# A change to a kernel

A Trainium2 kernel in raw Bass. Each change is traced through the code before it is run; then its result is given, and at the end why.

## The inputs

From the reference program:

~~~python
kernel_name = 'mk_decoder_preln_d2_seqx_r4_5f9f77'
~~~

The reference program's inputs, by name, type and shape:

~~~text
x: float32 [8, 112, 512]
ctx_2048: float32 [8, 375, 512]
mask_BxS2_ik0: int32 [8, 375]
mask_BxS2_bk0: bool [8, 375]
L0_attn_wq: float32 [512, 512]
L0_attn_bq: float32 [512]
L0_attn_wk: float32 [512, 512]
L0_attn_bk: float32 [512]
L0_attn_wv: float32 [512, 512]
L0_attn_bv: float32 [512]
L0_attn_wo: float32 [512, 512]
L0_attn_bo: float32 [512]
L0_xattn_Wq: float32 [512, 512]
L0_xattn_bq: float32 [512]
L0_xattn_Wk: float32 [512, 512]
L0_xattn_bk: float32 [512]
L0_xattn_Wv: float32 [512, 512]
L0_xattn_bv: float32 [512]
L0_xattn_Wo: float32 [512, 512]
L0_xattn_bo: float32 [512]
L0_xattn_ln_gamma: float32 [512]
L0_xattn_ln_beta: float32 [512]
L0_xattn_residual_scale: float32 []
L0_ffn_ln1_w: float32 [512]
L0_ffn_ln2_w: float32 [512]
L0_ffn_Wq: float32 [512, 4096]
L0_ffn_Wk: float32 [512, 512]
L0_ffn_Wv: float32 [512, 512]
L0_ffn_Wo: float32 [4096, 512]
L0_ffn_Wr: float32 [512, 32]
L0_ffn_expert_bias: float32 [32]
L0_ffn_Wg: float32 [32, 512, 256]
L0_ffn_Wu: float32 [32, 512, 256]
L0_ffn_Wd: float32 [32, 256, 512]
L0_ffn_Wsg: float32 [512, 256]
L0_ffn_Wsu: float32 [512, 256]
L0_ffn_Wsd: float32 [256, 512]
L1_attn_Wq: float32 [512, 512]
L1_attn_Wk: float32 [512, 512]
L1_attn_Wv: float32 [512, 512]
L1_attn_Wo: float32 [512, 512]
L1_attn_learnable_bias: float32 [32, 256]
L1_attn_softmax_offset: float32 [32]
L1_xattn_norm_w: float32 [512]
L1_xattn_wq: float32 [512, 512]
L1_xattn_wk: float32 [512, 512]
L1_xattn_wv: float32 [512, 512]
L1_xattn_wo: float32 [512, 512]
L1_xattn_wg: float32 [512, 512]
L1_ffn_w_gate: float32 [2048, 512]
L1_ffn_w_up: float32 [2048, 512]
L1_ffn_w_down: float32 [512, 2048]
~~~

## The kernel

This version passes the check below. Parts that the changes do not touch are left out, as marked.

~~~python
import math
from collections import namedtuple
from contextlib import ExitStack, contextmanager
import numpy as np
import concourse.bass as bass
from concourse import mybir
F32 = mybir.dt.float32
F32R = mybir.dt.float32r
BF16 = mybir.dt.bfloat16
I32 = mybir.dt.int32
U8 = mybir.dt.uint8
ALU = mybir.AluOpType
ACT = mybir.ActivationFunctionType
AX_X = mybir.AxisListType.X
P = 128
B, S, D = 8, 112, 512
KC = D // P
T = B * S
NH = 2
HB = B // NH
HT = T // NH
S2 = 375
CK = 3
# ... lines 24 to 27 left out
E_MOE, TOPK, EI = 32, 8, 256
# ... lines 29 to 36 left out
NR = 4
# ... lines 38 to 41 left out
NT = T // P
ROWS_AT = SBUF_TOP - 4 * NT * D
# ... lines 44 to 46 left out
HR = D + E_MOE
EW = 2 * KC * EI + NC * D
FFN = 2048
NG = 4
GQ = 8
# ... lines 52 to 73 left out
NROW = _at
NROW0 = 6 * D
def tiles_of(half):
    return -(-(half + 1) * HT // P)
def tile(k):
    return slice(k * P, (k + 1) * P)
def ring_parts(b):
    at, left = b * S % RT, S
# ... lines 82 to 84 left out
        at, left = (at + now) % RT, left - now
# ... lines 86 to 88 left out
def semaphores(nc, name):
    taken = []
    def sem(n):
        taken.append(nc.alloc_semaphore(f"{name}_{n}"))
# ... lines 93 to 96 left out
class Early:
    def __init__(self, srcs, raws, his, los, reuses=False, arrived=None):
        self.srcs, self.raws, self.his, self.los, self.reuses = srcs, raws, his, los, reuses
        self.arrived = arrived
# ... lines 101 to 106 left out
    def split_high(self, act, loaded, hi_done):
        act.wait_ge(loaded, 16 * len(self.raws))
        for raw, hi in zip(self.raws, self.his):
            act.activation(hi, raw, ACT.Copy).then_inc(hi_done, 1)
    def split_one_low(self, dve, n, hi_done, lo_done):
        dve.wait_ge(hi_done, n + 1)
        dve.tensor_tensor(self.los[n], self.raws[n], self.his[n].bitcast(F32), ALU.subtract).then_inc(lo_done, 1)
    def split_low(self, pool, hi_done, lo_done):
        for n, (raw, hi, lo) in enumerate(zip(self.raws, self.his, self.los)):
            pool.wait_ge(hi_done, n + 1)
# ... lines 117 to 124 stand in the diff
        self.front = ready or NT
        self.y = rows
        self.h = keep if kind == "ln_rms" else rows
        self.mv, self.var, self.rstd, self.ssq, self.ms, self.rrms = g.norm
        self.ahead, self.first = (), None
        (self.stats_done, self.aggr_done, self.var_done, self.rstd_done, self.h_done, self.ssq_done, self.ms_done,
         self.rrms_done, self.y_done, self.tr_done, self.hi_done, self.lo_done, self.early_in, self.early_hi,
         self.early_lo) = map(sem, ("stats", "aggr", "var", "rstd", "h", "ssq", "ms", "rrms", "y", "tr", "hi", "lo",
# ... lines 133 to 137 left out
    def load_ahead(self, sp):
        for dst, src in self.loads:
            sp.dma_start(dst, src).then_inc(self.arrived, 16)
# ... lines 141 to 147 left out
    def roots(self, pool, b):
# ... lines 149 to 152 left out
        if self.kind == "ln_rms":
# ... lines 154 to 158 left out
            pool.tensor_scalar(ms, ssq, self.eps2, None, ALU.add).then_inc(self.ms_done, 1)
            pool.wait_ge(self.ms_done, b + 1)
            pool.tensor_tensor(rrms, ms, power, ALU.pow).then_inc(self.rrms_done, 1)
    def rows(self, dve, b):
        dve.wait_ge(self.rstd_done, b + 1)
        dve.tensor_scalar(self.h[:, b, :], self.src[:, b, :], self.mv[:, b, 0:1], self.rstd[:, b:b + 1],
                          ALU.subtract, ALU.mult).then_inc(self.h_done, 1)
        if self.kind == "ln_rms":
            dve.wait_ge(self.rrms_done, b + 1)
# ... lines 168 to 173 stand in the diff
                sp.dma_start(dst, src).then_inc(arrived, 16)
        if not self.arrived:
            self.early.load(sp, self.early_in)
        for dst, src, arrived in self.ahead:
            sp.dma_start(dst, src).then_inc(arrived, 16)
    def low(self, dve, b):
        g = self.g
        dve.wait_ge(self.hi_done, b + 1)
        dve.tensor_tensor(g.hT_lo[:, :, tile(b)], g.bank[b][:, :].rearrange("p (k s) -> p k s", k=KC),
                          g.hT_hi[:, :, tile(b)].bitcast(F32), ALU.subtract).then_inc(self.lo_done, 1)
    def vector(self, dve):
        g, src, mv, rstd, h = self.g, self.src, self.mv, self.rstd, self.h
        if self.ready:
            for b in range(self.ready, NT):
# ... lines 188 to 194 stand in the diff
                self.low(dve, b)
            for b in range(self.ready, NT):
                self.rows(dve, b)
                self.low(dve, b)
# ... lines 199 to 211 left out
        for b in range(NT):
            dve.tensor_scalar(h[:, b, :], src[:, b, :], mv[:, b, 0:1], rstd[:, b:b + 1],
                              ALU.subtract, ALU.mult).then_inc(self.h_done, 1)
        for b in range(NT):
            self.low(dve, b)
    def gpsimd(self, pool):
# ... lines 218 to 224 left out
        pool.tensor_tensor(self.rstd[:, :], self.var[:, :], self.g.const("power"), ALU.pow).then_inc(self.rstd_done, 1)
        self.early.split_low(pool, self.early_hi, self.early_lo)
    def scalar(self, act):
        g = self.g
        def transposed_high(b):
            act.wait_ge(self.tr_done, b + 1)
            act.activation(g.hT_hi[:, :, tile(b)], g.bank[b][:, :].rearrange("p (k s) -> p k s", k=KC),
                           ACT.Copy).then_inc(self.hi_done, 1)
        if self.arrived:
            pieces = len(self.early.raws)
            act.wait_ge(self.arrived, 16 * pieces)
# ... lines 236 to 242 stand in the diff
        self.early.split_high(act, self.early_in, self.early_hi)
        for b in range(2, NT):
            transposed_high(b)
    def transposes(self, pe, at, to):
# ... lines 247 to 253 stand in the diff
            t.then_inc(self.tr_done, 1)
def mm3(pe, out, w_hi, w_lo, x_hi, x_lo, first, last):
# ... lines 256 to 258 left out
def project(nc, g, norm, name, w_dram, M, out, weights, bias=None, scale=None, rope=None, value=None, also=None,
            early=None, meanwhile=None, parts=None, spill=None, needs=None,
            halve=None, attend=None):
    with ExitStack() as ctx:
        def sb(n, shape, dt=F32):
            return ctx.enter_context(nc.sbuf_tensor(f"{name}_{n}", shape, dt))
# ... lines 265 to 273 left out
        hi_done, lo_done, mm_done, out_done = map(sem, ("hi", "lo", "mm", "out"))
# ... lines 275 to 465 left out
        def _(pe):
# ... lines 467 to 490 left out
            if value and not attend:
                pe.wait_ge(v_lo_done, 1)
                rows, count = (P, NT) if heads is None else (S, B)
# ... lines 494 to 505 left out
def self_attention(nc, g, block, sem, v_lo_done, out_done, all_out, halves_done, name, low, x, qT, kT, v, v_parts, heads, scale,
                   bias, wo_dram, tables_dram, v_bias=None, wo_bias=None, sink=None, bias_in=None, halves=None, q_even=None,
                   following=None):
    SG = heads // 16
    N = B * SG
# ... lines 511 to 514 left out
    at = [low]
    def sb(n, shape, dt=F32):
        made = nc.alloc_sbuf_tensor_at(f"{name}_{n}", shape, dt, offset=at[0])
        at[0] = (at[0] + 4 * math.prod(shape[1:]) + 31) // 32 * 32
# ... lines 519 to 534 left out
     r_done, oT_done, y_done, add_done, bo_done, sink_set) = map(sem, (
         "wo_in", "q", "s", "sr", "top", "sub", "exp", "t", "pT", "pv", "few", "rT", "r", "oT", "y", "add", "bo",
         "sink_set"))
# ... lines 538 to 560 left out
    def _(pool):
        def subtract(n, j):
# ... lines 563 to 702 left out
    def _(pe):
# ... lines 704 to 719 left out
        def turn(n, j):
            pe.wait_ge(exp_done, 4 * n + j + 1)
            if n == 0 and j < 2:
                pe.wait_ge(v_done, j + 1)
            elif 4 * n + j >= 2:
                pe.wait_ge(pT_done, 4 * n + j - 1)
            if n and j == 0 and batch_before(n - 1) is not None:
                pe.wait_ge(v_done, batch_before(n - 1) + 1)
            for r in range(4):
                t = pe.transpose(ps_t[j % 2][0:NK, r * S:(r + 1) * S], p_rows[:, n % 2, j, r, :],
                                 g.const("ident")[0:S, 0:S])
            t.then_inc(t_done, 1)
        def values(n):
            b = n // SG
            pe.wait_ge(pT_done, 4 * n + 4)
            pe.wait_ge(v_done, max(b + 1, EARLY))
            if n % SG == 0 and b:
                pe.wait_ge(oT_done, b)
            for r, (c, i) in enumerate(rounds(n)):
                for j in range(4):
                    at = HD * ((4 * c + j) * SG + i)
                    o = pe.matmul(ps_o[head_rows(j), c * S:(c + 1) * S], v[:, b % RV, at:at + HD], pT[0:S, j, r, :],
                                  start=(i == 0), stop=(i == SG - 1))
            if n % SG == 0 and b >= 2:
                pe.wait_ge(add_done, b - 1)
            for r, (c, i) in enumerate(rounds(n)):
                for j in range(4):
                    h = SG * c + i
                    o = pe.matmul(ps_y[head_rows(j), 0:S], one_of[0:NK, h, :], pT[:, j, r, :],
                                  start=(h == 0), stop=(h == 4 * SG - 1))
            o.then_inc(pv_done, 1)
# ... lines 751 to 798 left out
def cross_attention(nc, g, name, x, qT, ctx_dram, context, w_hi, w_lo, wo_dram, kind, k_bias=None, v_bias=None,
                    mask_cols=None, mask_row=None, gate=None, norm=None, following=None):
    H, HD = 16, 32
    UN = KC + CK
    clip = kind == "clip"
    with ExitStack() as ctx:
        def sb(n, shape, dt=F32):
            return ctx.enter_context(nc.sbuf_tensor(f"{name}_{n}", shape, dt))
# ... lines 807 to 819 left out
        if clip:
# ... lines 821 to 828 left out
            clip_done, beta_done, st_done, mv_done, var_done, rstd_done, sc_done = map(
                sem, ("clip", "beta", "st", "mv", "var", "rstd", "sc"))
# ... lines 831 to 839 left out
        ps_s, ps_kv, ps_o, ps_y = g.bank[0:4], g.bank[4:6], g.bank[6], g.bank[7]
        assert nc.sbuf_base <= (ROWS_AT if clip else GATE_AT - 4 * EW), (name, nc.sbuf_base, ROWS_AT if clip else GATE_AT - 4 * EW)
        block = ctx.enter_context(nc.Block())
        @block.sync
        def _(sp):
            sp.dma_start(wo[:, :, :], wo_dram).then_inc(wo_in, 16)
            for b in range(1, B):
# ... lines 847 to 852 stand in the diff
            def split_low(b):
                pool.wait_ge(c_hi_done, b)
                pool.tensor_tensor(c_lo[b % 2][:, :, :], c_raw[:, :, :], c_hi[b % 2][:, :, :].bitcast(F32),
                                   ALU.subtract).then_inc(c_lo_done, 1)
            def root(b):
                pool.wait_ge(var_done, b + 1)
                pool.tensor_tensor(rstd[:, :], var[:, :], g.const("power")[:, 0:1], ALU.pow).then_inc(rstd_done, 1)
# ... lines 860 to 898 left out
        def _(act):
            def split_high(b):
                act.wait_ge(c_in, 16 * b)
                if b >= 2:
                    act.wait_ge(kv_mm, UN * (b - 1))
                act.activation(c_hi[b % 2][:, :, :], c_raw[:, :, :], ACT.Copy).then_inc(c_hi_done, 1)
# ... lines 905 to 917 left out
            for b in range(B):
                for h in range(H):
# ... lines 920 to 925 stand in the diff
                n = UN * b + m
                if b >= B:
                    return
                dve.wait_ge(kv_mm, n + 1)
                if m < KC:
                    if k_bias is not None:
                        dve.tensor_scalar(kT[:, b % 2, m, :], ps_kv[n % 2][:, 0:S2P], k_bias[:, m:m + 1], None,
                                          ALU.add).then_inc(kv_done, 1)
                    else:
                        dve.tensor_copy(kT[:, b % 2, m, :], ps_kv[n % 2][:, 0:S2P]).then_inc(kv_done, 1)
                    return
                c = m - KC
                if clip:
                    dve.tensor_tensor(v[:, b % 2, c, :], ps_kv[n % 2][0:CW, :], v_bias, ALU.add).then_inc(kv_done, 1)
                else:
                    dve.tensor_scalar(v[:, b % 2, c, :], ps_kv[n % 2][0:CW, :], mask_cols[:, b * CK + c:b * CK + c + 1],
                                      None, ALU.mult).then_inc(kv_done, 1)
# ... lines 943 to 971 left out
            def heads_out(b):
# ... lines 973 to 980 left out
                if (b + 1) * S > RT:
                    dve.wait_ge(y_done, -(-((b + 1) * S - RT) // P))
# ... lines 983 to 985 left out
            def rows_of(b):
                dve.wait_ge(y_done, b + 1)
# ... lines 988 to 992 left out
            def add(b):
                dve.wait_ge(rows_done, b + 1)
                if clip:
# ... lines 996 to 1000 left out
                    dve.scalar_tensor_tensor(scaled[:, :], y_rows[:, :], mv[:, 0:1], norm.gamma,
                                             ALU.subtract, ALU.mult).then_inc(sc_done, 1)
                else:
                    dve.tensor_tensor(x[:, b, :], x[:, b, :], y_rows[:, :], ALU.add).then_inc(add_done, 1)
            def finish(b):
# ... lines 1006 to 1012 left out
                following.row_stats(dve, b)
            def clip_batch(b):
                if b:
                    heads_out(b - 1)
                for j in range(4):
# ... lines 1018 to 1026 stand in the diff
                    finish(b - 2)
                keys_values(b + 1, 2)
                for j in range(8, 12):
                    clip_scores(b, j)
                if b >= 2:
# ... lines 1032 to 1045 stand in the diff
                for h in range(4):
                    top(b, h)
                keys_values(b + 1, 0)
                turned(b, 0)
                turned(b, 1)
                if b:
                    heads_out(b - 1)
# ... lines 1053 to 1058 stand in the diff
                    rows_of(b - 2)
                turned(b, 4)
                turned(b, 5)
                if b >= 2:
                    add(b - 2)
                    finish(b - 2)
# ... lines 1065 to 1070 stand in the diff
                    if b >= 2:
                        if c == 2:
                            following.moments(dve, b - 2)
                        else:
                            following.rows(dve, b - 2)
                    keys_values(b + 1, 2 * c - 1)
# ... lines 1077 to 1082 stand in the diff
                if clip:
                    clip_batch(b)
                else:
                    max_batch(b)
            if not clip:
                inverse(B - 1)
            heads_out(B - 1)
            if clip:
# ... lines 1091 to 1095 left out
        def _(pe):
            def project_part(b, at, to):
                if b >= B:
                    return
                for i in range(at, to):
                    m, k = i // KC, i % KC
                    n = UN * b + m
                    if k == 0:
                        if m == 0 and b:
                            pe.wait_ge(c_lo_done, b)
                        if n >= 2:
                            pe.wait_ge(kv_done, n - 1)
# ... lines 1108 to 1115 left out
                    if k == KC - 1:
                        y.then_inc(kv_mm, 1)
            def head_rows(j):
                return slice(HD * j, HD * (j + 1))
            def scores(b, c):
# ... lines 1121 to 1123 left out
                if c == 0:
                    pe.wait_ge(kv_done, UN * b + KC)
# ... lines 1126 to 1143 left out
            def turn(b, h):
                pe.wait_ge(exp_done, H * b + h + 1)
                for kc in range(CK):
                    t = pe.transpose(ps_s[h % 4][0:CW, kc * S:(kc + 1) * S], p_rows[:, h % 4, kc * CW:(kc + 1) * CW],
                                     g.const("ident")[0:S, 0:S])
                t.then_inc(t_done, 1)
            def values(b, c):
                if c == 0:
                    pe.wait_ge(kv_done, UN * (b + 1))
                    if b:
                        pe.wait_ge(oT_done, b)
                if clip:
                    pe.wait_ge(exp_done, H * b + 4 * c + 4)
                else:
                    pe.wait_ge(pT_done, H * b + 4 * c + 4)
                at = slice(c * S, (c + 1) * S)
                for kc in range(CK):
                    for j in range(4):
                        o = pe.matmul(ps_o[head_rows(j), at], v[:, b % 2, kc, HD * (4 * c + j):HD * (4 * c + j + 1)],
                                      pT[:, c % 2, j, kc, :], start=(kc == 0), stop=(kc == CK - 1))
                o.then_inc(pv_done, 1)
# ... lines 1165 to 1176 left out
            def spread(b):
# ... lines 1178 to 1182 left out
                for c in range(KC):
                    r = pe.matmul(ps_y[:, c * S:(c + 1) * S], r_wide[:, 4 * c:4 * c + 4, :], g.const("ident")[0:S, 0:S],
                                  start=True, stop=True)
                r.then_inc(rT_mm, 1)
            def out_rows(at):
                pe.wait_ge(oT_done, at + 2)
# ... lines 1189 to 1206 stand in the diff
                project_part(b + 1, 22, 28)
                sums(b, 2)
                values(b, 3)
                sums(b, 3)
            def max_batch(b):
                for c in range(KC):
# ... lines 1213 to 1219 left out
                        project_part(b + 1, at, at + 4)
                        at += 4
# ... lines 1222 to 1227 stand in the diff
                    turn(b, 4 * c + 3)
                    project_part(b + 1, at + 2, at + 4)
                    if c + 1 < KC:
                        scores(b, c + 1)
                    values(b, c)
            project_part(0, 0, UN * KC)
            pe.wait_ge(wo_in, 16)
            if not clip:
# ... lines 1236 to 1244 left out
def group_attention(nc, g, name, x2, q, kT, v_parts, weights, wq_dram, wo_dram, rope, causal, refill):
    N = NG * B
    UG = NH * GQ
    LEAD = 12
    DEEP = N - HB
# ... lines 1250 to 1252 left out
    with ExitStack() as ctx:
        def sb(n, shape, dt=F32):
            return ctx.enter_context(nc.sbuf_tensor(f"{name}_{n}", shape, dt))
# ... lines 1256 to 1274 left out
        (s_done, sr_done, top_done, sub_done, exp_done, den_done, r_done, pn_done, t_done, ph_done, pT_done, pv_done, oh_done, ol_done,
         y_done, add_done) = map(sem, (
# ... lines 1277 to 1345 left out
        def _(pool):
# ... lines 1347 to 1358 left out
            def subtract(n, u):
# ... lines 1360 to 1449 left out
        def _(dve):
# ... lines 1451 to 1489 left out
            def add(grp, k):
                o = NT * grp + k
                dve.wait_ge(y_done, o + 1)
                if grp:
                    dve.wait_ge(add_done, o - NT + 1)
                dve.tensor_tensor(x2[:, k, :], ps_y[o % 2][:, :], x2[:, k, :], ALU.add).then_inc(add_done, 1)
# ... lines 1496 to 1498 left out
            def heads_low(n, u):
                grp, b = divmod(n, B)
                dve.wait_ge(oh_done, 2 * n + u + 1)
                for k, to, at in parts_of(b):
                    place = (NT * grp + k) % 2
                    o = dve.tensor_tensor(oT_lo[:, place, 4 * u:4 * u + 4, to], heads(ps_o[u])[:, :, at],
                                          oT_hi[:, place, 4 * u:4 * u + 4, to].bitcast(F32), ALU.subtract)
                o.then_inc(ol_done, 1)
# ... lines 1507 to 1515 left out
            for n in range(N):
# ... lines 1517 to 1524 left out
                cosine(unit_a(n))
                put_q(unit_a(n))
# ... lines 1527 to 1539 stand in the diff
            def query(i):
                if not exists(i):
                    return
# ... lines 1543 to 1552 left out
            def scores(n):
# ... lines 1554 to 1556 left out
                for u in range(2):
                    if n == DEEP:
                        pe.wait_ge(cos_done, NG * UG)
# ... lines 1560 to 1565 left out
            def turn(n, u):
                pe.wait_ge(pn_done, 2 * n + u + 1)
                for j in range(4):
                    t = pe.transpose(score_bank(n, u)[0:S, j * S:(j + 1) * S], p_at(n, u)[:, j, :], g.const("ident")[0:S, 0:S])
                t.then_inc(t_done, 1)
            def values(n):
                grp, b = divmod(n, B)
                for u in range(2):
                    pe.wait_ge(pT_done, 2 * n + u + 1)
                    if n:
                        pe.wait_ge(ol_done, 2 * n - 1 + u)
                    at = slice(grp * P, (grp + 1) * P)
                    mm3(pe, ps_o[u][:, 0:W], v_parts[0](b)[:, at], v_parts[1](b)[:, at], pT_hi[:, u], pT_lo[:, u], True, True
                        ).then_inc(pv_done, 1)
            def out_rows(grp, k, at_head, to_head):
# ... lines 1581 to 1593 left out
                if to_head == GQ:
                    y.then_inc(y_done, 1)
            for i in range(GQ + 1):
                query(i)
            scores(0)
# ... lines 1599 to 1606 stand in the diff
                    tiles_now = [(grp, k, at, at + GQ // 2) for grp, k, _, _ in tiles_now for at in (0, GQ // 2)]
# ... lines 1608 to 1616 stand in the diff
    with ExitStack() as ctx:
        def sb(n, shape, dt=F32):
            return ctx.enter_context(nc.sbuf_tensor(f"{name}_{n}", shape, dt))
        sem = ctx.enter_context(semaphores(nc, name))
        front_at = (nc.sbuf_base + 31) // 32 * 32
        scT = sb("scT", [E_MOE, T])
# ... lines 1623 to 1646 left out
        before = sb("before", [P, P], BF16)
# ... lines 1648 to 1655 left out
        row = sb("row", [P, NT, TOPK])
# ... lines 1657 to 1678 left out
        rows = [sb(f"slot_rows{i}", [P, HR]) for i in range(NR - 1)]
# ... lines 1680 to 1708 left out
        (zero_set, c16_done, aggr_done, sq_done, ms_done, rrms_done, y_done, tr_done, hT_done, x_done) = map(sem, (
            "zero", "c16", "aggr", "sq", "ms", "rrms", "y", "tr", "hT", "x"))
# ... lines 1711 to 1726 left out
        def load_even(e, i, into, arrived):
            e.wait_ge(summed[i], 16 * pairs_in(0, NBLK))
            for h in range(LOADS):
                to = min(2 * h + 2, NT)
# ... lines 1731 to 2009 left out
            dve.tensor_copy(before[:, :], mconst("before")).then_inc(c16_done, 1)
            dve.tensor_copy(steps[:, :], mconst("steps")[0:E_MOE]).then_inc(c16_done, 1)
            dve.tensor_copy(id16[:, :], mconst("id")[0:E_MOE]).then_inc(c16_done, 1)
# ... lines 2013 to 2161 left out
                    t = pe.transpose(ps_n[b % 4][:, tile(k)], y[:, b, tile(k)], g.const("ident"))
# ... lines 2163 to 2248 left out
def experts(nc, g, norm, name, w_dram, E, acc, weights, shares_dram=None):
    U = NH * NC
    DT = NH * KC
    with ExitStack() as ctx:
        def sb(n, shape, dt=F32):
            return ctx.enter_context(nc.sbuf_tensor(f"{name}_{n}", shape, dt))
# ... lines 2255 to 2368 left out
        def _(pe):
# ... lines 2370 to 2389 left out
            def body(e, slot, first, last):
                if first:
                    pe.wait_ge(norm.early_lo, 2)
                    pe.wait_ge(norm.lo_done, tiles_of(0))
                pe.wait_ge(lo_done, NP_ * (e + 1))
# ... lines 2395 to 2401 left out
                if first:
                    pe.wait_ge(norm.lo_done, NT)
# ... lines 2404 to 2410 left out
def add_back(nc, g, name, x, acc, out):
    with semaphores(nc, name) as sem, nc.Block() as block:
# ... lines 2413 to 2419 left out
                    t = pe.transpose(g.bank[b % 4][:, tile(k)], acc[:, k, tile(b)], g.const("ident"))
                t.then_inc(t_done, 1)
        @block.vector
        def _(dve):
            for b in range(NT):
                dve.wait_ge(t_done, b + 1)
                dve.tensor_tensor(x[:, b, :], g.bank[b % 4][:, :], x[:, b, :], ALU.add).then_inc(x_done, 1)
        @block.sync
        def _(sp):
            rows = out.rearrange("b s d -> (b s) d")
            for at, to in ((0, 4), (4, NT)):
                sp.wait_ge(x_done, to)
                sp.dma_start(rows[at * P:to * P].rearrange("(k p) d -> p k d", p=P), x[:, at:to, :]).then_inc(stored, 16)
            sp.wait_ge(stored, 32)
@contextmanager
def transposed(nc, g, name):
# ... lines 2436 to 2441 stand in the diff
        yield hi, lo
def flat(w):
# ... lines 2444 to 2446 left out
First = namedtuple("First", "loads x_in consts_in")
OutputNorm = namedtuple("OutputNorm", "rs bo_rs gamma beta")
def program(nc, a, out):
    with ExitStack() as ctx:
        def sb(n, shape, dt=F32):
            return ctx.enter_context(nc.sbuf_tensor(n, shape, dt))
        g = Shared()
        g.bank = [ctx.enter_context(nc.psum_tensor(f"bank{i}", [P, 512], F32)) for i in range(8)]
        consts = sb("consts", [P, NCONST])
        rows = sb("late_rows", [P, NROW - NROW0])
# ... lines 2457 to 2460 left out
        g.const = lambda n: consts[:, CONSTS[n][0]:CONSTS[n][0] + CONSTS[n][1]]
        def row(n):
            at, width = ROWS[n]
            return rows0[:, at:at + width] if at < NROW0 else rows[:, at - NROW0:at - NROW0 + width]
        g.row = row
# ... lines 2466 to 2473 left out
        norm_rows = nc.alloc_sbuf_tensor_at("norm_rows", [P, NT, D], F32, offset=ROWS_AT)
# ... lines 2475 to 2477 left out
        loaded = nc.alloc_semaphore("loaded")
        ready = nc.alloc_semaphore("ready")
        x_spilled = nc.dram_tensor("x_spilled", (P, NT, D), F32).ap()
        x_out, x_back = nc.alloc_semaphore("x_out"), nc.alloc_semaphore("x_back")
        x_kv_in, x_ctx_in, y_kv_in, y_ctx_in, b_bias_in, y_mask_in = (
# ... lines 2483 to 2494 stand in the diff
        small_loads = [(pvec[:, :], a["pvec"], pvec_in), (x_mask[:, :], a["x_mask"], loaded), (y_mask[:, :], a["y_mask"], loaded),
                       (rows0[:, :], a["rows"][0:NROW0].partition_broadcast(P), loaded),
                       (rows[:, :], a["rows"][NROW0:NROW].partition_broadcast(P), loaded)]
        def small_parts(dve):
            dve.memset(g.ones[:, :], 1.0).then_inc(ready, 1)
            dve.wait_ge(loaded, 16 * 4)
            dve.tensor_scalar(x_high[:, :], x_mask[:, :], 0.5, 100.0, ALU.is_gt, ALU.mult).then_inc(ready, 1)
            dve.tensor_copy(y_valid[:, :], y_mask[:, :]).then_inc(ready, 1)
            dve.tensor_scalar(rs[:, :], g.row("res_scale"), 0.0, 0.3, ALU.max, ALU.min).then_inc(ready, 1)
            dve.wait_ge(ready, 4)
            dve.tensor_scalar(bo_rs[:, :], g.row("x_bo"), rs[:, 0:1], None, ALU.mult).then_inc(ready, 1)
            dve.tensor_scalar(x_high[:, :], x_high[:, :], 50.0, None, ALU.subtract).then_inc(ready, 1)
        def weight_pair(st, name, raw=None):
            raw = raw if raw is not None else st.enter_context(nc.sbuf_tensor(f"{name}_raw", [P, 2, KC * P], F32))
            return raw, *(st.enter_context(nc.sbuf_tensor(f"{name}_{n}", [P, 2, KC * P], F32R)) for n in ("w_hi", "w_lo"))
        def first_pair(w_dram, weights, reuses=False):
            return Early([w_dram[u] for u in range(2)], *([w[:, u, :] for u in range(2)] for w in weights), reuses)
        def context_parts(st, name):
            return tuple(st.enter_context(nc.sbuf_tensor(f"{name}_c_{n}", [P, KC, S2P], dt))
                         for n, dt in (("raw", F32), ("hi", F32R), ("lo", F32R)))
        def expert_weights(st, name, raw):
            return (raw,
                    st.enter_context(nc.sbuf_tensor(f"{name}_w_hi", [P, 2, EW], F32R)),
                    st.enter_context(nc.sbuf_tensor(f"{name}_w_lo", [P, 2, EW], F32R)))
# ... lines 2519 to 2523 left out
        with ExitStack() as st:
# ... lines 2525 to 2528 left out
            x_norm = Norm(nc, g, "x_norm", x, "ln", rows=norm_rows, ready=NT - 1, arrived=x_raw_in,
                          loads=[(x_raw[:, u, :], a["x_wq"][u]) for u in range(2)])
            with transposed(nc, g, "a"), value_parts(nc, "a") as v_parts, ExitStack() as w:
                low = (nc.sbuf_base + 31) // 32 * 32
                weights = weight_pair(w, "a")
                attend = Attend(v_parts, lambda block, sem, *done: self_attention(
                    nc, g, block, sem, *done, "a_att", low, x, qk[:, 0:KC], qk[:, KC:2 * KC], v, v_parts, 16, 32 ** -0.5,
                    lambda sg, j: causal, a["a_wo"], a["spread4"], v_bias=g.row("a_bv")[0:S], wo_bias=g.row("a_bo"),
                    following=x_norm))
# ... lines 2538 to 2540 left out
        with ExitStack() as st:
            q = st.enter_context(nc.sbuf_tensor("x_q", [P, KC, T], F32))
            kv_hi = st.enter_context(nc.sbuf_tensor("x_kv_hi", [P, 2, KC, D], F32R))
            kv_lo = st.enter_context(nc.sbuf_tensor("x_kv_lo", [P, 2, KC, D], F32R))
            context = context_parts(st, "x")
            with transposed(nc, g, "x"), ExitStack() as w:
                weights = weight_pair(w, "x", x_raw)
                kv_raw = w.enter_context(nc.sbuf_tensor("x_kv_raw", [P, 2 * KC * D], F32))
                x_norm.begin(w, first_pair(a["x_wq"], weights), [(kv_raw[:, :], a["x_wkv"], x_kv_in),
                                                                 (context[0][:, :, :], a["ctxT"][0], x_ctx_in)])
# ... lines 2551 to 2557 stand in the diff
                                            beta=g.row("beta")), following=f_norm)
        first_two.close()
        with ExitStack() as st:
            v_lo = st.enter_context(nc.sbuf_tensor("f_v_lo", [S, B, D], F32R))
# ... lines 2562 to 2567 stand in the diff
            with transposed(nc, g, "f"):
                with ExitStack() as w:
                    f_norm.begin(w, first_pair(a["f_wk"], weights))
                    project(nc, g, f_norm, "f_k", a["f_wk"], NG, kT, weights, rope=rope, value=(a["f_wv"], None, NG, P, None),
                            early=first_pair(a["f_wq"][0], weights, reuses=True), parts=v_parts,
                            spill=(x[:, :, :], x_spilled, x_out))
                with nc.sbuf_tensor("f_q", [P, GQ, T], F32) as q:
                    group_attention(nc, g, "f_att", x2, q, kT, v_parts, weights, a["f_wq"], a["f_wo"], rope,
                                    causal, refill=(x[:, :, :], x_spilled, x_back))
        moe(nc, g, "m", x, x_back, x2, g.row("ln2_w"), a["m_wr"], g.row("expert_bias"), a["m_consts"],
# ... lines 2578 to 2580 left out
        with ExitStack() as st:
# ... lines 2582 to 2586 left out
            y_norm = Norm(nc, g, "y_norm", x, "ln_rms", eps2=1e-6, w=norm_w[:, :], keep=norm_rows, rows=norm_rows, ready=NT - 1,
                          arrived=y_raw_in, loads=[(y_raw[:, u, :], a["y_wq"][u]) for u in range(2)])
            with transposed(nc, g, "b"), value_parts(nc, "b") as v_parts, ExitStack() as w:
                low = (nc.sbuf_base + 31) // 32 * 32
                weights = weight_pair(w, "b")
# ... lines 2592 to 2600 left out
                attend = Attend(v_parts, lambda block, sem, *done: self_attention(
                    nc, g, block, sem, *done, "b_att", low, x, qk[:, 0:KC], qk[:, KC:2 * KC], v, v_parts, 32, 16 ** -0.5,
                    lambda sg, j: bias[:, 16 * sg + 4 * j:16 * sg + 4 * j + 4, :], a["b_wo"], a["spread8"],
                    sink=g.row("offset")[0:S], bias_in=b_bias_in, halves=g.const("halves"), q_even=q_even, following=y_norm))
                project(nc, g, norm, "b_proj", a["b_wqk"], 2 * KC, qk, weights, rope=(g.const("cos16"), g.const("sin16"), 8),
                        value=(a["b_wv"], v, 32, 16, None), meanwhile=mask_to_bias, halve=(q_even, g.const("halves")),
                        attend=attend)
# ... lines 2608 to 2613 stand in the diff
            with transposed(nc, g, "y"), ExitStack() as w:
                weights = weight_pair(w, "y", y_raw)
                kv_raw = w.enter_context(nc.sbuf_tensor("y_kv_raw", [P, 2 * KC * D], F32))
                y_norm.begin(w, first_pair(a["y_wq"], weights), [(kv_raw[:, :], a["y_wkv"], y_kv_in),
                                                                 (context[0][:, :, :], a["ctxT"][0], y_ctx_in)])
                project(nc, g, y_norm, "y_proj", a["y_wq"], KC, q, weights, scale=32 ** -0.5,
                        value=(a["y_wg"], gate, None, None, None), also=(a["y_wkv"], kv_raw, flat(kv_hi), flat(kv_lo), y_kv_in),
# ... lines 2621 to 2631 stand in the diff
                experts(nc, g, z_norm, "z_exp", a["z_w"], FFN // EI, acc, weights)
            add_back(nc, g, "z_add", x, acc, out)
def chunked(w):
    k, m = w.shape[0] // P, w.shape[1] // P
# ... lines 2636 to 2647 left out
def packed(i):
# ... lines 2649 to 2660 left out
        at = np.arange(P) % half
# ... lines 2662 to 2665 left out
    for heads in (4, 8):
# ... lines 2667 to 2669 left out
        to = np.arange(P)
# ... lines 2671 to 2678 left out
    at = np.arange(P)
# ... lines 2680 to 2686 left out
    put_m("id", np.tile(at[:, None], (1, 2)).astype(np.float32))
# ... lines 2688 to 2721 left out
    for n, keys, values in (("x_wkv", "L0_xattn_Wk", "L0_xattn_Wv"), ("y_wkv", "L1_xattn_wk", "L1_xattn_wv")):
# ... lines 2723 to 2740 left out
~~~

## The check

Each version is built for the chip and then run in the instruction-level simulator with its race detector on. The run must end, and the outputs must be finite and agree with the reference within bounds. A version can fail by a data race, a semaphore race, a deadlock, NaN or inf, wrong values, a read of memory that it has not written, or a refusal by the build. The simulator fills memory that was never written with NaN and refuses most reads of bytes that still belong to an earlier tile. The race detector takes semaphore waits and drains, with what follows from them, as order. Queue order serves between TensorE's matmuls and transposes, except in the row-tile case below; on another engine it does not order a compute instruction's write after an earlier compute instruction's read, whatever the distance. It also counts as data races, when nothing orders them, two engines on one PSUM bank and 32-partition quadrant, reads included; two matmuls from different row tiles of one tiling mode into one bank and quadrant; and two Pool instructions in which different Q7 cores both read or both write the same 16 partitions, the cores being counted from each operand's start partition. A wait on an engine's compute instruction covers its earlier compute instructions. Most reads of SBUF or PSUM bytes last written under another tensor's name are refused, padding included.

## Change 1, to the kernel above

~~~diff
--- before.py
+++ after.py
@@ -117,8 +117,9 @@
             pool.tensor_tensor(lo, raw, hi.bitcast(F32), ALU.subtract).then_inc(lo_done, 1)
 class Norm:
     def __init__(self, nc, g, name, src, kind, eps2=0.0, w=None, keep=None, rows=None, ready=0, loads=(),
-                 arrived=None):
+                 arrived=None, lead_parts=None):
         self.loads, self.arrived = loads, arrived
+        self.lead_parts, self.lead = lead_parts, tiles_of(0) if lead_parts else 0
         self.stack = ExitStack()
         sem = self.stack.enter_context(semaphores(nc, name))
         self.g, self.src, self.kind, self.eps2, self.w, self.ready = g, src, kind, eps2, w, ready
@@ -168,6 +169,19 @@
             dve.wait_ge(self.h_done, b + 1)
             dve.scalar_tensor_tensor(self.y[:, b, :], self.h[:, b, :], self.rrms[:, b:b + 1], self.w,
                                      ALU.mult, ALU.mult).then_inc(self.y_done, 1)
+    def lead_transposes(self, pe, b, bank):
+        pe.wait_ge(self.h_done if self.kind == "ln" else self.y_done, b + 1)
+        for k in range(KC):
+            t = pe.transpose(bank[:, tile(k)], self.y[:, b, tile(k)], self.g.const("ident"))
+        t.then_inc(self.tr_done, 1)
+    def lead_high(self, act, b, bank):
+        act.wait_ge(self.tr_done, b + 1)
+        act.activation(self.lead_parts[0][:, :, tile(b)], bank[:, :].rearrange("p (k s) -> p k s", k=KC),
+                       ACT.Copy).then_inc(self.hi_done, 1)
+    def lead_low(self, dve, b, bank):
+        dve.wait_ge(self.hi_done, b + 1)
+        dve.tensor_tensor(self.lead_parts[1][:, :, tile(b)], bank[:, :].rearrange("p (k s) -> p k s", k=KC),
+                          self.lead_parts[0][:, :, tile(b)].bitcast(F32), ALU.subtract).then_inc(self.lo_done, 1)
     def sync(self, sp):
         if self.first:
             for dst, src, arrived in self.first.loads:
@@ -188,7 +202,8 @@
                 self.moments(dve, b)
             pieces = len(self.early.raws)
             for b in range(tiles_of(0)):
-                self.low(dve, b)
+                if b >= self.lead:
+                    self.low(dve, b)
                 if b < pieces:
                     self.early.split_one_low(dve, b, self.early_hi, self.early_lo)
             for b in range(tiles_of(0), self.ready):
@@ -236,7 +251,8 @@
             for b in range(NT):
                 if b < pieces:
                     act.activation(self.early.his[b], self.early.raws[b], ACT.Copy).then_inc(self.early_hi, 1)
-                transposed_high(b)
+                if b >= self.lead:
+                    transposed_high(b)
             return
         for b in range(2):
             transposed_high(b)
@@ -247,7 +263,7 @@
         g, ready = self.g, self.h_done if self.kind == "ln" else self.y_done
         if self.first and at == 0:
             pe.wait_ge(self.first.consts_in, 16)
-        for b in range(at, to):
+        for b in range(max(at, self.lead), to):
             pe.wait_ge(ready, b + 1)
             for k in range(KC):
                 t = pe.transpose(g.bank[b][:, tile(k)], self.y[:, b, tile(k)], g.const("ident"))
@@ -847,6 +863,8 @@
                 if b > 1:
                     sp.wait_ge(c_lo_done, b - 1)
                 sp.dma_start(c_raw[:, :, :], ctx_dram[b]).then_inc(c_in, 16)
+            if clip:
+                sp.wait_ge(kv_mm, UN * B)
             following.load_ahead(sp)
         @block.gpsimd
         def _(pool):
@@ -920,6 +938,10 @@
                     exponent(b, h)
                     if h == 11 and b + 2 < B:
                         split_high(b + 2)
+                    if b == B - 1 and clip and h == 3:
+                        following.lead_high(act, 0, ps_kv[0])
+                    if b == B - 1 and h % 4 == 3 and h // 4 + clip < following.lead:
+                        following.lead_high(act, h // 4 + clip, ps_kv[(h // 4 + clip) % 2])
         @block.vector
         def _(dve):
             def keys_values(b, m):
@@ -1018,9 +1040,11 @@
                     clip_scores(b, j)
                 keys_values(b + 1, 0)
                 keys_values(b + 1, 1)
+                lead_low(b, 0)
                 if b >= 2:
                     rows_of(b - 2)
                     add(b - 2)
+                lead_low(b, 1)
                 for j in range(4, 8):
                     clip_scores(b, j)
                 if b >= 2:
@@ -1032,14 +1056,19 @@
                     following.moments(dve, b - 2)
                 keys_values(b + 1, 3)
                 keys_values(b + 1, 4)
+                lead_low(b, 2)
                 for j in range(12, 16):
                     clip_scores(b, j)
+                lead_low(b, 3)
                 inverse_sums(b, 0)
                 inverse_sums(b, 1)
                 keys_values(b + 1, 5)
                 if b >= 3:
                     following.rows(dve, b - 3)
                 keys_values(b + 1, 6)
+            def lead_low(b, t):
+                if b == B - 1:
+                    following.lead_low(dve, t, ps_kv[t % 2])
             def max_batch(b):
                 if b:
                     inverse(b - 1)
@@ -1053,6 +1082,7 @@
                 turned(b, 2)
                 turned(b, 3)
                 keys_values(b + 1, 1)
+                lead_low(b, 0)
                 for h in range(4, 8):
                     top(b, h)
                 if b >= 2:
@@ -1065,6 +1095,7 @@
                 turned(b, 6)
                 turned(b, 7)
                 keys_values(b + 1, 2)
+                lead_low(b, 1)
                 for c in range(2, KC):
                     for j in range(4):
                         top(b, 4 * c + j)
@@ -1077,6 +1108,7 @@
                     for j in range(4):
                         turned(b, 4 * c + j)
                     keys_values(b + 1, 2 * c)
+                    lead_low(b, c)
             for m in range(UN):
                 keys_values(0, m)
             for b in range(B):
@@ -1189,18 +1221,28 @@
                 for k in range(KC):
                     y = pe.matmul(ps_y[:, :], oT[:, k, tile(at % 3)], wo[:, k, :], start=(k == 0), stop=(k == KC - 1))
                 y.then_inc(y_done, 1)
+            def lead(b, t):
+                if b == B - 1:
+                    pe.wait_ge(kv_done, UN * B)
+                    if t >= 2:
+                        pe.wait_ge(following.lo_done, t - 1)
+                    following.lead_transposes(pe, t, ps_kv[t % 2])
             def clip_batch(b):
                 scores(b, 0)
                 project_part(b + 1, 0, 8)
+                lead(b, 0)
+                lead(b, 1)
                 if b >= 2:
                     out_rows(b - 2)
                 scores(b, 1)
                 values(b, 0)
                 project_part(b + 1, 8, 15)
+                lead(b, 2)
                 scores(b, 2)
                 values(b, 1)
                 sums(b, 0)
                 project_part(b + 1, 15, 22)
+                lead(b, 3)
                 scores(b, 3)
                 values(b, 2)
                 sums(b, 1)
@@ -1222,6 +1264,7 @@
                     turn(b, 4 * c)
                     turn(b, 4 * c + 1)
                     project_part(b + 1, at, at + 2)
+                    lead(b, c)
                     if c == 0 and b:
                         spread(b - 1)
                     turn(b, 4 * c + 2)
@@ -1527,13 +1570,17 @@
                 for m in softmax_in(n):
                     for u in range(2):
                         denominator(m, u)
+                if n + 1 >= DEEP:
+                    for u in range(2):
+                        heads_low(n, u)
                 for grp, k, _, to in full_at(n):
                     if to == GQ:
                         add(grp, k)
                 if n % B < 2:
                     output_weights(n // B, n % B)
-                for u in range(2):
-                    heads_low(n, u)
+                if n + 1 < DEEP:
+                    for u in range(2):
+                        heads_low(n, u)
             add(NG - 1, NT - 1)
         @block.tensor
         def _(pe):
@@ -1599,8 +1646,9 @@
             for i in range(GQ + 1, LEAD):
                 query(i)
             for n in range(N):
-                for u in range(2):
-                    turn(n, u)
+                if n < DEEP:
+                    for u in range(2):
+                        turn(n, u)
                 query(unit_a(n))
                 tiles_now = list(full_at(n))
                 if n + 2 >= DEEP:
@@ -1608,9 +1656,15 @@
                     out_rows(*tiles_now.pop(0))
                 for m in softmax_in(n):
                     scores(m)
+                if n + 1 >= DEEP:
+                    values(n)
                 for now in tiles_now:
                     out_rows(*now)
-                values(n)
+                if n + 1 < DEEP:
+                    values(n)
+                elif n + 1 < N:
+                    for u in range(2):
+                        turn(n + 1, u)
                 query(unit_b(n))
             out_rows(NG - 1, NT - 1, 0, GQ)
 def moe(nc, g, name, x, x_back, x2, w, wr_dram, bias, consts_dram, w_dram, rows_dram, sums_dram):
@@ -2436,6 +2490,9 @@
     with nc.sbuf_tensor(f"{name}_hT_hi", [P, KC, T], F32R) as hi, nc.sbuf_tensor(f"{name}_hT_lo", [P, KC, T], F32R) as lo:
         g.hT_hi, g.hT_lo = hi, lo
         yield
+def lead_parts(nc, name, at):
+    return tuple(nc.alloc_sbuf_tensor_at(f"{name}_lead_{n}", [P, KC, T], F32R, offset=at + 4 * KC * T * i)
+                 for i, n in enumerate(("hi", "lo")))
 @contextmanager
 def value_parts(nc, name):
     with nc.sbuf_tensor(f"{name}_v_hi", [P, KC, D], F32R) as hi, nc.sbuf_tensor(f"{name}_v_lo", [P, KC, D], F32R) as lo:
@@ -2483,12 +2540,13 @@
             nc.alloc_semaphore(n) for n in ("x_kv_in", "x_ctx_in", "y_kv_in", "y_ctx_in", "b_bias_in", "y_mask_in"))
         to_mixture = ctx.enter_context(ExitStack())
         x2 = to_mixture.enter_context(nc.sbuf_tensor("f_x2", [P, NT, D], F32))
+        f_raw_at = (nc.sbuf_base + 31) // 32 * 32 + 4 * B * D + 4 * NG * T
         first_two = ctx.enter_context(ExitStack())
         rows0 = first_two.enter_context(nc.sbuf_tensor("early_rows", [P, NROW0], F32))
         bo_rs = first_two.enter_context(nc.sbuf_tensor("bo_rs", [P, D], F32))
         pvec_in, consts_in = nc.alloc_semaphore("pvec_in"), nc.alloc_semaphore("consts_in")
         pair_in = [nc.alloc_semaphore(f"x_in{i}") for i in range((NT + 1) // 2)]
-        x_raw_in, y_raw_in, z_raw_in = (nc.alloc_semaphore(n) for n in ("x_raw_in", "y_raw_in", "z_raw_in"))
+        x_raw_in, f_raw_in, y_raw_in, z_raw_in = (nc.alloc_semaphore(n) for n in ("x_raw_in", "f_raw_in", "y_raw_in", "z_raw_in"))
         first = First(loads=[(x[:, 2 * i:min(2 * i + 2, NT), :], a["x"][2 * i:min(2 * i + 2, NT)].rearrange("k p d -> p k d"),
                               pair_in[i]) for i in range((NT + 1) // 2)] + [(consts[:, :], a["consts"], consts_in)],
                       x_in=pair_in, consts_in=consts_in)
@@ -2551,7 +2609,10 @@
                 project(nc, g, x_norm, "x_proj", a["x_wq"], KC, q, weights, bias=pvec[:, 8:12], scale=32 ** -0.5,
                         also=(a["x_wkv"], kv_raw, flat(kv_hi), flat(kv_lo), x_kv_in),
                         early=Early([a["ctxT"][0]], *([c[:, :, :]] for c in context), arrived=x_ctx_in))
-            f_norm = Norm(nc, g, "f_norm", x, "ln_rms", eps2=1e-5, w=g.row("ln1_w"), keep=x2, rows=norm_rows, ready=NT - 1)
+            f_raw = nc.alloc_sbuf_tensor_at("f_lead_raw", [P, 2, KC * P], F32, offset=f_raw_at)
+            f_norm = Norm(nc, g, "f_norm", x, "ln_rms", eps2=1e-5, w=g.row("ln1_w"), keep=x2, rows=norm_rows, ready=NT - 1,
+                          arrived=f_raw_in, loads=[(f_raw[:, u, :], a["f_wk"][u]) for u in range(2)],
+                          lead_parts=lead_parts(nc, "f", f_raw_at + 3 * 4 * 2 * KC * P))
             cross_attention(nc, g, "x_att", x, q, a["ctxT"], context, kv_hi, kv_lo, a["x_wo"], "clip", k_bias=pvec[:, 12:16],
                             v_bias=g.row("x_bv")[0:CW], mask_cols=x_high,
                             norm=OutputNorm(rs=rs[:, 0:1], bo_rs=bo_rs[:, :], gamma=g.row("gamma"),
@@ -2562,6 +2623,7 @@
             v_hi = nc.alloc_sbuf_tensor_at("f_v_hi", [S, B, D], F32R, offset=x_at)
             v_parts = (lambda b: v_hi[:, b, :]), (lambda b: v_lo[:, b, :])
             kT = st.enter_context(nc.sbuf_tensor("f_kT", [P, NG, T], F32))
+            assert (nc.sbuf_base + 31) // 32 * 32 == f_raw_at
             weights = weight_pair(st, "f")
             causal = g.const("causal")[0:S].unsqueeze(1).broadcast_to([S, 4, S])
             rope = (g.const("cos128"), g.const("sin128"), 0)
@@ -2608,6 +2670,7 @@
             gate = nc.alloc_sbuf_tensor_at("y_gate", [P, NT, D], F32, offset=GATE_AT)
         with ExitStack() as st:
             q = st.enter_context(nc.sbuf_tensor("y_q", [P, KC, T], F32))
+            z_hT_at = (nc.sbuf_base + 31) // 32 * 32
             kv_hi = st.enter_context(nc.sbuf_tensor("y_kv_hi", [P, 2, KC, D], F32R))
             kv_lo = st.enter_context(nc.sbuf_tensor("y_kv_lo", [P, 2, KC, D], F32R))
             context = context_parts(st, "y")
@@ -2621,11 +2684,13 @@
                         early=Early([a["ctxT"][0]], *([c[:, :, :]] for c in context), arrived=y_ctx_in))
             z_raw = nc.alloc_sbuf_tensor_at("z_raw", [P, EW], F32, offset=GATE_AT - 4 * EW)
             z_norm = Norm(nc, g, "z_norm", x, "ln", rows=norm_rows, ready=NT - 1, arrived=z_raw_in,
+                          lead_parts=lead_parts(nc, "z", z_hT_at),
                           loads=[(z_raw[:, i * PW:(i + 1) * PW], a["z_w"][0, :, i * PW:(i + 1) * PW]) for i in range(NP_)])
             cross_attention(nc, g, "y_att", x, q, a["ctxT"], context, kv_hi, kv_lo, a["y_wo"], "max", mask_cols=y_valid,
                             mask_row=y_bias, gate=gate, following=z_norm)
         with ExitStack() as st:
             acc = st.enter_context(nc.sbuf_tensor("z_acc", [P, KC, T], F32))
+            assert (nc.sbuf_base + 31) // 32 * 32 == z_hT_at
             with transposed(nc, g, "z"), ExitStack() as w:
                 weights = expert_weights(w, "z", z_raw)
                 z_norm.begin(w, first_expert(a["z_w"], weights))
~~~

### Trace

1. Hunks in order.
- `Norm` gains `lead_parts`, with `lead = tiles_of(0)` when given, plus `lead_transposes`, `lead_high` and `lead_low` on `tr_done`, `hi_done`, `lo_done`.
- `vector`, `scalar` and `transposes` skip tiles below `lead`.
- `cross_attention`: SP waits for `kv_mm` at `UN * B` when `clip`. ACT, DVE and PE handle lead tiles in the last batch through `ps_kv` (banks 4 and 5).
- `group_attention`: `heads_low`, `turn` and `values` move for late n.
- New helper `lead_parts` allocates `{name}_lead_hi` and `{name}_lead_lo` at fixed offsets.
- `program`: `f_raw_at`, `z_hT_at`, `f_raw_in`, `f_lead_raw`, two asserts, and `f_norm` and `z_norm` with lead parts.

2. Sizes. HT = 448, so `tiles_of(0)` = ceil(448/128) = 4 and `lead` = 4; NT = 7. UN = KC + CK = 7, so `UN * B` = 56. Each lead tensor takes 4·4·896 = 14336 bytes per partition.

3. Are the rows ready for the lead? In `clip_batch`, `following.rows(dve, b - 3)` at b = 6 gives tile 3, so `y_done` reaches 4 before batch 7. In `max_batch`, `rows(dve, b - 2)` at b = 6 gives tile 4. Tiles 0 to 3 exist in both cases.

4. Can bank reuse race? `lead` begins with `pe.wait_ge(kv_done, UN * B)`, so DVE has drained every projection from banks 4 and 5. Tile 2 reuses bank 4 after `lo_done` 1 and tile 3 reuses bank 5 after `lo_done` 2. `lead_low(t)` itself follows `hi_done` t+1, so ACT's read is also complete, and ACT and DVE read a bank one after the other. All four `transpose` outputs fit one 512-column bank. Closed.

5. Can the clip order deadlock at b = 7?
- PE: scores 0, lead 0, lead 1, `out_rows(5)`, scores 1, values 0, lead 2, scores 2, values 1, lead 3, scores 3.
- ACT: lead highs 0 and 1 after exponent 3, high 2 after exponent 7, high 3 after exponent 11.
- DVE: scores 0 to 3, low 0, `rows_of(5)`, `add(5)`, low 1, scores 4 to 7, scores 8 to 11, low 2, scores 12 to 15, low 3.

`out_rows(5)` needs `oT_done` 7, which `heads_out(6)` supplies at the start of the DVE batch. Lead 2 needs low 0 and lead 3 needs low 1; both precede any score that PE has yet to issue. No cycle appears in the printed lines.

6. The max order: PE performs `lead(b, c)` once per c. ACT handles tile h//4 after h = 3, 7, 11 and 15. DVE handles lows 0, 1, then c = 2 and 3 after `turned(b, 4 * c + j)`. Lead 2 at c = 2 needs only low 0, and lead 3 at c = 3 needs low 1, which stands before DVE's c = 2 loop. No cycle is visible here either.

7. Do the lead writes overwrite live bytes? For z, the start is the end of `y_q`, so 28672 bytes fall inside `y_kv_hi` and `y_kv_lo` (16384 each). Their last readers are the projections, covered by `kv_done` 56; ACT writes only after `tr_done`, and DVE only after `hi_done`. For f, let X be the rounded base after `f_x2`. The raw pair starts at X + 16384 + 14336 = X + 30720, and the lead starts 12288 bytes later. `early_rows`, `bo_rs` and `x_q` take 12288 + 2048 + 14336 = 28672 bytes, but allocations between them may be in left-out lines, so the exact neighbour is not settled. Where it is `x_kv_hi`, `sp.wait_ge(kv_mm, UN * B)` orders the DMA after its last read.

8. Do the asserts hold? `f_v_lo` takes 4·8·512 bytes and `kT` takes 4·4·896, exactly the two terms added in `f_raw_at`; both are multiples of 32. `z_acc` has the size of `y_q`. The three tensors of `weight_pair(st, "f")` take 4096 bytes each, so `f_hT_hi` lands at `f_raw_at + 12288`. The addresses match.

9. Do the names match as well as the addresses? The preload writes `f_raw = nc.alloc_sbuf_tensor_at("f_lead_raw", ...)` through `loads=[(f_raw[:, u, :], a["f_wk"][u]) ...]`. In the f section the unchanged line is `weights = weight_pair(st, "f")`. It passes no raw, so `weight_pair` allocates a fresh `f_raw` over the same bytes. In the older uses, `weight_pair(w, "x", x_raw)` and `weight_pair(w, "y", y_raw)` hand on the very handle that was loaded.

10. Is `f_raw` written under its own name anywhere first? `f_norm.begin(w, first_pair(a["f_wk"], weights))` builds `Early` with `raws` from `weights[0]`, the new `f_raw`. `Norm.sync` has `if not self.arrived: self.early.load(sp, self.early_in)`; `arrived=f_raw_in` is now set, so that load is skipped. ACT then waits for `self.arrived` at 16·2 = 32 and runs `act.activation(self.early.his[b], self.early.raws[b], ACT.Copy)` with b = 0. Those bytes were last written under `f_lead_raw` and are read as `f_raw`. The check states that most such reads are refused.

11. Is the same true of the split rows? `lead_high` and `lead_low` write `f_lead_hi` and `f_lead_lo`. `transposed(nc, g, "f")` opens `f_hT_hi` and `f_hT_lo` at the same addresses, and tiles 0 to 3 are skipped by `if b >= self.lead`. A projection that reads columns of tile 0 through `g.hT_hi` therefore reads bytes written under `f_lead_hi`. The z section repeats this with `z_lead_hi` and `z_hT_hi`; its raw tensor is safe, since `expert_weights(w, "z", z_raw)` passes the handle.

12. `group_attention`, briefly. `turn(n + 1)` after `values(n)` and the earlier `heads_low` depend on `full_at`, `softmax_in` and the pT lines, which are partly left out. It runs after the f projection in any case, so it cannot be met before step 10.

13. Weighing. The cross-attention lead is ordered by `kv_done`, `tr_done`, `hi_done` and `lo_done`, and no race or cycle was found there. The refused reads in steps 10 and 11 occur on every schedule. The earliest is expected when the f projection first reads `f_raw` or `f_hT_hi`. The remaining doubt is the unseen layout before `x_q`. The forecast is a refused read of another tensor's bytes.

Verdict before the run: it reads memory that it has not written, or goes out of bounds (chance of passing: 13 in 100).

### Result

The version read memory that it had not written, or went out of bounds.

~~~text
RuntimeError: Attempt to read data for sbuf tensor f_raw (id: 81) accessed memory that's potentially conflicting with
  - f_lead_raw_2236 (line 2612, 
~~~

## Trying a fix

Steps 10 and 11 found it: `f_raw` (id 81) is the fresh tensor of `weight_pair(st, "f")`, and `f_lead_raw_2236`, from line 2612, the preloaded one. The message is cut after that line number. The f and z `hT` pairs repeat the slip; every reader needs the written handle.

~~~diff
--- before.py
+++ after.py
@@ -2487,7 +2487,7 @@
             sp.wait_ge(stored, 32)
 @contextmanager
-def transposed(nc, g, name):
+def transposed(nc, g, name, lead=None):
     with nc.sbuf_tensor(f"{name}_hT_hi", [P, KC, T], F32R) as hi, nc.sbuf_tensor(f"{name}_hT_lo", [P, KC, T], F32R) as lo:
-        g.hT_hi, g.hT_lo = hi, lo
+        g.hT_hi, g.hT_lo = lead or (hi, lo)
         yield
 def lead_parts(nc, name, at):
@@ -2625,8 +2625,8 @@
             kT = st.enter_context(nc.sbuf_tensor("f_kT", [P, NG, T], F32))
             assert (nc.sbuf_base + 31) // 32 * 32 == f_raw_at
-            weights = weight_pair(st, "f")
+            weights = (f_raw, *weight_pair(st, "f")[1:])
             causal = g.const("causal")[0:S].unsqueeze(1).broadcast_to([S, 4, S])
             rope = (g.const("cos128"), g.const("sin128"), 0)
-            with transposed(nc, g, "f"):
+            with transposed(nc, g, "f", f_norm.lead_parts):
                 with ExitStack() as w:
                     f_norm.begin(w, first_pair(a["f_wk"], weights))
@@ -2692,5 +2692,5 @@
             acc = st.enter_context(nc.sbuf_tensor("z_acc", [P, KC, T], F32))
             assert (nc.sbuf_base + 31) // 32 * 32 == z_hT_at
-            with transposed(nc, g, "z"), ExitStack() as w:
+            with transposed(nc, g, "z", z_norm.lead_parts), ExitStack() as w:
                 weights = expert_weights(w, "z", z_raw)
                 z_norm.begin(w, first_expert(a["z_w"], weights))
~~~

Raw weights and all seven tiles of both parts are now written and read through one handle each. The stack tensors remain as reserved room, so addresses and space totals stand. The risk lies in what the refusal hid: in `group_attention`, `values(n)` now precedes some `out_rows`, while `heads_low(n)` may refill the same `oT_lo` place. Whether a wait on `y_done` guards this stands in left-out lines. A pass is somewhat more likely than not. Chance of passing: 64 in 100.

The patched version passed the check.

The run confirms that reading through the written handles is accepted, f and z alike, and that the check finds no fault beyond the names, `group_attention` included; the patched version was not run on a chip. The patch moves no byte and adds no wait, so the engines do the same work as before: it satisfies the naming rule and only quiets the check. It gives up no part of the change. The `hT` edits were not tested apart.

## Why change 1 failed

The check's rule decides the case: most reads of bytes last written under another tensor's name are refused, whatever the address, and ACT's read of `f_raw` was one. Before the change, `self.early.load` filled the same `f_raw` that ACT then read; `arrived=f_raw_in` now makes `if not self.arrived:` skip it.

Address, shape and dtype agree, and ACT waits for 32 on `f_raw_in`. The Trainium skill's DMA page says the full increment means that the data has landed. By the code a chip would therefore read the right weights: only the checker objects. The chip case is not run.

The trace in hindsight. Steps 9 and 10 decided it and hold. Step 11's reads of the lead tensors through `f_hT_hi` and `z_hT_hi` were not reached by the failing run; the readers, inside `project` and `group_attention` for f and `experts` for z, are left out.

Step 7 left the neighbours before `x_q` unsettled, and step 12 rested on left-out lines. The patched version keeps both the layout and the reordering of `group_attention`, and the check found no fault there.

To carry over. When bytes are written ahead into a fixed-offset tensor, by a DMA or by an engine, check that each later reader names that same tensor, unless the bytes are first written again under the reader's own name: equal addresses, even asserted, do not satisfy a checker that tracks bytes by tensor name.
